# A change to a kernel

A Trainium2 kernel in raw Bass for eight cores. Each change is traced through the code before it is run; then its result is given, and at the end why.

## The inputs

From the reference program:

~~~python
kernel_name = 'mk_dlrm_tower_d1_rec_r8_3e640b'
~~~

The reference program's inputs, by name, type and shape, before any split over the cores:

~~~text
dense_ctx: float32 [2048, 16]
ids: int32 [2048, 32]
tbl_0: float32 [1250, 64]
tbl_1: float32 [1250, 64]
tbl_2: float32 [1000, 64]
tbl_3: float32 [12500, 64]
tbl_4: float32 [125000, 64]
tbl_5: float32 [1250, 64]
tbl_6: float32 [1000, 64]
tbl_7: float32 [1250, 64]
tbl_8: float32 [1250, 64]
tbl_9: float32 [125000, 64]
tbl_10: float32 [1000, 64]
tbl_11: float32 [12500, 64]
tbl_12: float32 [1000, 64]
tbl_13: float32 [1000, 64]
tbl_14: float32 [125000, 64]
tbl_15: float32 [1000, 64]
tbl_16: float32 [1000, 64]
tbl_17: float32 [12500, 64]
tbl_18: float32 [1250, 64]
tbl_19: float32 [1000, 64]
tbl_20: float32 [12500, 64]
tbl_21: float32 [1000, 64]
tbl_22: float32 [1250, 64]
tbl_23: float32 [1000, 64]
tbl_24: float32 [1000, 64]
tbl_25: float32 [1000, 64]
tbl_26: float32 [1250, 64]
tbl_27: float32 [1250, 64]
tbl_28: float32 [12500, 64]
tbl_29: float32 [12500, 64]
tbl_30: float32 [1000, 64]
tbl_31: float32 [1000, 64]
W_top1: float32 [512, 512]
b_top1: float32 [512]
W_top2: float32 [512, 256]
b_top2: float32 [256]
W_top3: float32 [256, 1]
L0_rec_kernel: float32 [64, 496, 64]
~~~

## The kernel

This version passes the check below.

~~~python
from contextlib import ExitStack
import numpy as np
import concourse.bass as bass
from concourse import mybir
F32 = mybir.dt.float32
I32 = mybir.dt.int32
U32 = mybir.dt.uint32
ALU = mybir.AluOpType
ACT = mybir.ActivationFunctionType
CORES = 8
BATCH, FIELDS, DIM, DENSE = 2048, 32, 64, 16
H1, H2 = 512, 256
N = BATCH // CORES
SUBS = N // 128
PAIRS = FIELDS * (FIELDS - 1) // 2
PHASES = FIELDS // 2
Z_BLOCKS = (PAIRS + DENSE) // 128
Z_BANKS = Z_BLOCKS // 2
H1_BLOCKS, H2_BLOCKS = H1 // 128, H2 // 128
T_SLOTS = 2
PROD_SLOTS = 8
LOOKUP_FIELDS = {0: (2, 6), 2: (10, 12), 4: (13, 15), 6: (16, 19)}
LOOKUP_PHASES = list(LOOKUP_FIELDS)
LOOKUP_ROWS, LOOKUP_CHUNKS = 1000, 8
LOOKUP_PARTITIONS = LOOKUP_ROWS // LOOKUP_CHUNKS
ORDER = [f for f in range(FIELDS) if all(f not in pair for pair in LOOKUP_FIELDS.values())]
for phase, pair in LOOKUP_FIELDS.items():
    ORDER[2 * phase:2 * phase] = pair
def pair_row(r, c):
    r, c = sorted((ORDER[r], ORDER[c]))
    return r * (FIELDS - 1) - r * (r - 1) // 2 + c - r - 1
def units_in_order():
    units = []
    for m in range(1, PHASES):
        left = list(range(m))
        if len(units) % 2:
            units.append((m, left.pop(min(1, m - 1))))
        if len(left) % 2:
            left = left[1:] + left[:1] if left[0] == 0 else left
        units += [(m, k) for k in left]
    return units
UNITS = units_in_order()
TAILS = PHASES // 2
K_COLS = len(UNITS) * 2 * DIM
def unit_col(m, k):
    return (m * (m - 1) // 2 + k) * 2 * DIM
def tail_col(t):
    return K_COLS + t * DIM
def plan():
    items = [(b[0], (a, b), None) for a, b in zip(UNITS[::2], UNITS[1::2])]
    half = max(i for i, item in enumerate(items) if item[0] <= PHASES // 2 - 1) + 1
    items.insert(half, (PHASES // 2 - 1, None, 0))
    items.append((PHASES - 1, None, 1))
    z_rows = [None] * (Z_BLOCKS * 128)
    for i, (_, units, group) in enumerate(items):
        bank, place = divmod(i // 2, 16)
        for q in range(4):
            row = 128 * (2 * bank + i % 2) + 32 * q + 2 * place
            if units is None:
                t = 4 * group + q
                z_rows[row] = pair_row(4 * t, 4 * t + 1)
                z_rows[row + 1] = pair_row(4 * t + 2, 4 * t + 3)
            else:
                m, k = units[q % 2]
                c = 2 * m + q // 2
                z_rows[row] = pair_row(2 * k, c)
                z_rows[row + 1] = pair_row(2 * k + 1, c)
    for j in range(2):
        for q in range(4):
            for e in range(2):
                z_rows[128 * (2 + j) + 32 * q + 30 + e] = PAIRS + 8 * j + 2 * q + e
    assert sorted(z_rows) == list(range(PAIRS + DENSE))
    return items, z_rows
HALVES = (slice(0, 64), slice(64, 128))
ITEM_LIST, Z_ROWS = plan()
ITEMS = len(ITEM_LIST)
FIRST_ITEM = [min(i for i, x in enumerate(ITEM_LIST) if x[0] >= m) for m in range(PHASES)]
POOL_ITEMS = [46, 50, 54]
H_AT = 50
def transpose_before(item):
    return [p for p in range(1, PHASES)
            if max(0, FIRST_ITEM[p] - (0 if p < 5 else 1 if p < 7 else 3 if p < 11 else 6)) == item]
def one_hots_before(item):
    chunks = [(n, j) for n in (2, 3) for j in range(LOOKUP_CHUNKS)]
    return chunks[4:][2 * item - 2:2 * item] if item else chunks[:4]
def by_vector(i):
    return i + 1 - sum(j <= i for j in POOL_ITEMS)
def wait_multiplied(engine, i, vector_sem, pool_sem):
    if i in POOL_ITEMS:
        engine.wait_ge(pool_sem, POOL_ITEMS.index(i) + 1)
    else:
        engine.wait_ge(vector_sem, by_vector(i))
def dlrm_tower(nc, ids, lookup_ids, lookup_rows, tables, k_phases, k_tails, w1, b1, w2, b2, w3, dense,
               sel_in, ident_in, y_out):
    ctx = ExitStack()
    with ctx:
        def sb(name, shape, dt=F32):
            return ctx.enter_context(nc.sbuf_tensor(name, shape, dt))
        def psum(name, shape):
            return ctx.enter_context(nc.psum_tensor(name, shape, F32))
        def sem(name):
            return ctx.enter_context(nc.semaphore(name))
        k_sb = sb("k_sb", [128, K_COLS + TAILS * DIM])
        idx = sb("idx", [128, PHASES * 2 * SUBS], I32)
        wanted = sb("wanted", [LOOKUP_PARTITIONS, len(LOOKUP_PHASES), 2, N], I32)
        row_of = sb("row_of", [LOOKUP_PARTITIONS, LOOKUP_CHUNKS])
        stage = sb("stage", [128, PHASES, SUBS, 2, DIM])
        looked_in = sb("looked_in", [LOOKUP_PARTITIONS, len(LOOKUP_PHASES), 2, LOOKUP_CHUNKS, DIM])
        e_t = sb("e_t", [128, PHASES, N])
        e_tail = sb("e_tail", [128, TAILS, N])
        prod = sb("prod", [128, PROD_SLOTS // 2, 4, 2, N])
        one_hot = [prod[0:LOOKUP_PARTITIONS, 2 * n:2 * n + 2].rearrange("p a q j n -> p (a q j) n").rearrange(
            "p (c f) n -> p c f n", f=2) for n in range(2)]
        one_hot += [k_sb[0:LOOKUP_PARTITIONS, unit_col(m, 0):unit_col(m, 0) + LOOKUP_CHUNKS * 2 * N].rearrange(
            "p (c f n) -> p c f n", c=LOOKUP_CHUNKS, f=2) for m in (13, 10)]
        t_sb = sb("t_sb", [128, 4, N])
        w1_sb = sb("w1_sb", [128, Z_BLOCKS, H1])
        w2_sb = sb("w2_sb", [128, H1_BLOCKS, H2])
        w3_sb = sb("w3_sb", [128, H2_BLOCKS])
        b1_sb = sb("b1_sb", [128, H1_BLOCKS])
        b2_sb = sb("b2_sb", [128, H2_BLOCKS])
        z_sb = sb("z_sb", [128, Z_BLOCKS, N])
        dense_sb = sb("dense_sb", [128, 2, N])
        h1_sb = sb("h1_sb", [128, H1_BLOCKS, N])
        h2_sb = sb("h2_sb", [128, H2_BLOCKS, N])
        y_sb = sb("y_sb", [1, N])
        sel = sb("sel", [128, 62])
        ident = sb("ident", [128, 128])
        t_ps = psum("t_ps", [128, T_SLOTS, 4, N])
        z_ps = psum("z_ps", [128, Z_BANKS, 2, N])
        e_ps = psum("e_ps", [128, 2, N])
        h1_ps = psum("h1_ps", [128, 2, N])
        ident_loaded = sem("ident_loaded")
        sel_loaded = sem("sel_loaded")
        idx_loaded = sem("idx_loaded")
        wanted_loaded = [sem(f"wanted_loaded{h}") for h in range(2)]
        lookups_loaded = [sem(f"lookups_loaded{p}") for p in LOOKUP_PHASES]
        one_hot_ready = sem("one_hot_ready")
        k_loaded = [sem(f"k_loaded{m}") for m in range(PHASES)]
        dense_zeroed = sem("dense_zeroed")
        dense_loaded = sem("dense_loaded")
        mlp_weights_loaded = sem("mlp_weights_loaded")
        gathered = [sem(f"gathered{p}") for p in range(PHASES)]
        transposed = sem("transposed")
        e_t_ready = sem("e_t_ready")
        e_tail_ready = sem("e_tail_ready")
        items_formed = sem("items_formed")
        items_multiplied = sem("items_multiplied")
        items_copied = sem("items_copied")
        pool_multiplied = sem("pool_multiplied")
        items_summed = sem("items_summed")
        z_stored = sem("z_stored")
        h1_formed = sem("h1_formed")
        h1_stored = sem("h1_stored")
        h2_formed = sem("h2_formed")
        h2_stored = sem("h2_stored")
        y_formed = sem("y_formed")
        y_stored = sem("y_stored")
        y_written = sem("y_written")
        def e_out(p):
            return (e_ps, h1_ps)[p % 2][:, 0, :]
        def prod_slot(i):
            return prod[:, i // 2 % (PROD_SLOTS // 2), :, i % 2, :]
        def by_pairs(chunks):
            return chunks.rearrange("p (a b) n -> p a b n", b=2)
        def rows_of(i):
            _, units, group = ITEM_LIST[i]
            if units is None:
                return by_pairs(e_tail[:, 4 * group:4 * group + 4, :])
            first, second = units[0][1], units[1][1]
            return e_t[:, first:second + 1:second - first, :].unsqueeze(1).to_broadcast([128, 2, 2, N])
        block = ctx.enter_context(nc.Block())
        @block.gpsimd
        def _(pool):
            nc.gpsimd.memset(dense_sb[:], 0.0).then_inc(dense_zeroed, 1)
            pool.wait_ge(idx_loaded, 16)
            for p in range(PHASES):
                if p in LOOKUP_PHASES:
                    continue
                for field in range(2):
                    for sub in range(SUBS):
                        column = (p * 2 + field) * SUBS + sub
                        pool.indirect_dma_start(
                            stage[:, p, sub, field, :], None, tables[2 * p + field],
                            bass.IndirectOffsetOnAxis(
                                ap=idx[:, column:column + 1].bitcast(U32), axis=0),
                        ).then_inc(gathered[p], 16)
                    if p > 1:
                        pool.wait_ge(gathered[p], (field + 1) * SUBS * 16)
            for n, i in enumerate(POOL_ITEMS):
                pool.wait_ge(items_summed, i // 2 * 2 - PROD_SLOTS + 2)
                pool.wait_ge(items_copied, n + 1)
                nc.gpsimd.tensor_tensor(
                    by_pairs(prod_slot(i)), by_pairs(t_sb[:]), rows_of(i), ALU.mult
                ).then_inc(pool_multiplied, 1)
        @block.sync
        def _(sp):
            def load_tables(n):
                for field in range(2):
                    sp.dma_start(looked_in[:, n, field], tables[2 * LOOKUP_PHASES[n] + field].rearrange(
                        "(p j) d -> p j d", j=LOOKUP_CHUNKS)).then_inc(lookups_loaded[n], 16)
            def load_k(m):
                sp.dma_start(k_sb[:, unit_col(m, 0):unit_col(m, m)], k_phases[m]
                             ).then_inc(k_loaded[m], 16)
            def load_wanted(h):
                sp.dma_start(wanted[:, 2 * h:2 * h + 2].rearrange("p l f n -> p (l f) n"),
                             lookup_ids[4 * h:4 * h + 4].unsqueeze(0).to_broadcast(
                                 [LOOKUP_PARTITIONS, 4, N])).then_inc(wanted_loaded[h], 16)
            sp.dma_start(idx[:], ids).then_inc(idx_loaded, 16)
            sp.dma_start(row_of[:], lookup_rows).then_inc(wanted_loaded[0], 16)
            load_wanted(0)
            load_tables(0)
            sp.dma_start(ident[:], ident_in).then_inc(ident_loaded, 16)
            load_tables(1)
            for m in range(1, 4):
                load_k(m)
            load_wanted(1)
            load_tables(2)
            load_k(4)
            sp.dma_start(sel[:], sel_in).then_inc(sel_loaded, 16)
            load_tables(3)
            for m in range(5, 7):
                load_k(m)
            sp.wait_ge(dense_zeroed, 1)
            for q in range(4):
                sp.dma_start(dense_sb[32 * q + 30:32 * q + 32], dense[q]).then_inc(dense_loaded, 16)
            for m in range(7, PHASES):
                sp.wait_ge(e_t_ready, m - 3)
                load_k(m)
                if m == 7:
                    sp.dma_start(k_sb[:, K_COLS:], k_tails).then_inc(k_loaded[0], 16)
            for to, source in ((w1_sb, w1), (w2_sb, w2), (w3_sb, w3), (b1_sb, b1), (b2_sb, b2)):
                sp.dma_start(to[:], source).then_inc(mlp_weights_loaded, 16)
        @block.tensor
        def _(pe):
            def transpose_phase(p):
                if p > 1:
                    pe.wait_ge(e_tail_ready, p - 1)
                if p in LOOKUP_PHASES:
                    look_up(p)
                    return
                pe.wait_ge(gathered[p], 2 * SUBS * 16)
                for sub in range(SUBS):
                    last = nc.tensor.transpose(e_out(p)[:, sub * 128:(sub + 1) * 128],
                                               stage[:, p, sub].rearrange("p f d -> p (f d)"), ident[:])
                last.then_inc(transposed, 1)
            def look_up(p):
                n = LOOKUP_PHASES.index(p)
                pe.wait_ge(lookups_loaded[n], 2 * 16)
                for j in range(LOOKUP_CHUNKS):
                    pe.wait_ge(one_hot_ready, n * LOOKUP_CHUNKS + j + 1)
                    for field, here in enumerate(HALVES):
                        last = nc.tensor.matmul(e_out(p)[here], looked_in[:, n, field, j],
                                                one_hot[n][:, j, field],
                                                start=j == 0, stop=j == LOOKUP_CHUNKS - 1)
                last.then_inc(transposed, 1)
            def form(i):
                phase, units, group = ITEM_LIST[i]
                slot = i % T_SLOTS
                pe.wait_ge(e_t_ready, phase + 1)
                if i >= T_SLOTS:
                    wait_multiplied(pe, i - T_SLOTS, items_multiplied, items_copied)
                if units is None:
                    pe.wait_ge(k_loaded[0], 16)
                    for q in range(4):
                        t = 4 * group + q
                        col = tail_col(t)
                        for odd, here in enumerate(HALVES):
                            rows, m = HALVES[1 - odd], 2 * t + odd
                            last = nc.tensor.matmul(t_ps[here, slot, q, :], k_sb[rows, col:col + DIM],
                                                    e_t[rows, m, :], start=q % 2 == 0, stop=q % 2 == 1)
                else:
                    for m in sorted({m for m, _ in units}):
                        pe.wait_ge(k_loaded[m], 16)
                    for b, (m, k) in enumerate(units):
                        col = unit_col(m, k)
                        for a, rows in enumerate(HALVES):
                            last = nc.tensor.matmul(t_ps[:, slot, 2 * a + b, :],
                                                    k_sb[rows, col:col + 2 * DIM], e_t[rows, m, :],
                                                    start=b == 0, stop=b == 1)
                last.then_inc(items_formed, 1)
            def sum_two(i):
                if i == 0:
                    pe.wait_ge(sel_loaded, 16)
                bank, place = divmod(i // 2, 16)
                selector = sel[:, 30 - 2 * place:62 - 2 * place]
                two = prod[:, i // 2 % (PROD_SLOTS // 2)]
                for j in range(2):
                    wait_multiplied(pe, i + j, items_multiplied, pool_multiplied)
                for q in range(4):
                    last = nc.tensor.matmul(z_ps[32 * q:32 * q + 32, bank], selector, two[:, q],
                                            start=place == 0, stop=place == 15 or i == ITEMS - 2)
                last.then_inc(items_summed, 2)
            def h1_out(n):
                return (h1_ps, e_ps)[n // 2][:, n % 2, :]
            def h1_step(n, b, starts):
                return nc.tensor.matmul(h1_out(n), w1_sb[:, b, n * 128:(n + 1) * 128], z_sb[:, b, :],
                                        start=starts and b == 0 and n % 2 == 0,
                                        stop=b == Z_BLOCKS - 1 and n % 2 == 1)
            def h1_first_half():
                pe.wait_ge(mlp_weights_loaded, 5 * 16)
                pe.wait_ge(z_stored, 2)
                pe.wait_ge(e_tail_ready, PHASES)
                for n in range(H1_BLOCKS):
                    for b in range(Z_BLOCKS // 2):
                        h1_step(n, b, True)
            def mlp_end():
                for b in range(Z_BLOCKS // 2, Z_BLOCKS):
                    pe.wait_ge(z_stored, b + 1)
                    for n in range(H1_BLOCKS):
                        last = h1_step(n, b, False)
                        if b == Z_BLOCKS - 1 and n % 2:
                            last.then_inc(h1_formed, 2)
                for b in range(H1_BLOCKS):
                    pe.wait_ge(h1_stored, b + 1)
                    for j in range(H2_BLOCKS):
                        last = nc.tensor.matmul(t_ps[:, 0, 2 * j, :], w2_sb[:, b, j * 128:(j + 1) * 128],
                                                h1_sb[:, b, :], start=b == 0, stop=b == H1_BLOCKS - 1)
                        if b == H1_BLOCKS - 1:
                            last.then_inc(h2_formed, 1)
                for j in range(H2_BLOCKS):
                    pe.wait_ge(h2_stored, j + 1)
                    last = nc.tensor.matmul(t_ps[0:1, 1, 0, :], w3_sb[:, j:j + 1], h2_sb[:, j, :],
                                            start=j == 0, stop=j == H2_BLOCKS - 1)
                last.then_inc(y_formed, 1)
            look_up(0)
            pe.wait_ge(ident_loaded, 16)
            for i in range(ITEMS):
                for p in transpose_before(i):
                    transpose_phase(p)
                if i == H_AT:
                    h1_first_half()
                form(i)
                if i % 2 and i > 1:
                    sum_two(i - 3)
            sum_two(ITEMS - 2)
            mlp_end()
        @block.vector
        def _(dve):
            def multiply(i):
                if i >= PROD_SLOTS:
                    dve.wait_ge(items_summed, i // 2 * 2 - PROD_SLOTS + 2)
                if ITEM_LIST[i][1] is None:
                    dve.wait_ge(e_tail_ready, ITEM_LIST[i][0] + 1)
                else:
                    dve.wait_ge(e_t_ready, ITEM_LIST[i][0] + 1)
                dve.wait_ge(items_formed, i + 1)
                nc.vector.tensor_tensor(
                    by_pairs(prod_slot(i)), by_pairs(t_ps[:, i % T_SLOTS]), rows_of(i), ALU.mult
                ).then_inc(items_multiplied, 1)
            def one_hot_chunk(n, j):
                for field in range(2):
                    last = nc.vector.tensor_scalar(one_hot[n][:, j, field], wanted[:, n, field],
                                                   row_of[:, j:j + 1], None, ALU.is_equal)
                last.then_inc(one_hot_ready, 1)
            dve.wait_ge(wanted_loaded[0], 2 * 16)
            for n in range(2):
                for j in range(LOOKUP_CHUNKS):
                    one_hot_chunk(n, j)
            dve.wait_ge(wanted_loaded[1], 16)
            for i in range(ITEMS):
                for n, j in one_hots_before(i):
                    one_hot_chunk(n, j)
                if i not in POOL_ITEMS:
                    multiply(i)
            dve.wait_ge(dense_loaded, 4 * 16)
            dve.wait_ge(items_summed, ITEMS)
            for j in range(2):
                nc.vector.tensor_tensor(z_sb[:, 2 + j, :], z_ps[:, 1, j, :], dense_sb[:, j, :], ALU.add
                                        ).then_inc(z_stored, 1)
        @block.scalar
        def _(act):
            def copy_phase(p):
                act.wait_ge(transposed, p + 1)
                nc.scalar.copy(e_t[:, p, :], e_out(p)).then_inc(e_t_ready, 1)
                here = HALVES[p % 2]
                nc.scalar.copy(e_tail[here, p // 2, :], e_out(p)[here]).then_inc(e_tail_ready, 1)
            def copy_item(i):
                n = POOL_ITEMS.index(i)
                act.wait_ge(items_formed, i + 1)
                if n > 0:
                    act.wait_ge(pool_multiplied, n)
                nc.scalar.copy(t_sb[:], t_ps[:, i % T_SLOTS]).then_inc(items_copied, 1)
            def store_first_bank():
                act.wait_ge(items_summed, 32)
                for j in range(2):
                    nc.scalar.copy(z_sb[:, j, :], z_ps[:, 0, j]).then_inc(z_stored, 1)
            def relu(to, source, bias):
                return nc.scalar.activation(to, source, ACT.Relu, bias=bias)
            copy_phase(0)
            for i in range(ITEMS):
                for p in transpose_before(i):
                    copy_phase(p)
                if i in POOL_ITEMS:
                    copy_item(i)
                if i == 35:
                    store_first_bank()
            for n in range(H1_BLOCKS):
                act.wait_ge(h1_formed, n + 1)
                relu(h1_sb[:, n, :], (h1_ps, e_ps)[n // 2][:, n % 2, :], b1_sb[:, n:n + 1]
                     ).then_inc(h1_stored, 1)
            for j in range(H2_BLOCKS):
                act.wait_ge(h2_formed, j + 1)
                relu(h2_sb[:, j, :], t_ps[:, 0, 2 * j, :], b2_sb[:, j:j + 1]).then_inc(h2_stored, 1)
            act.wait_ge(y_formed, 1)
            nc.scalar.copy(y_sb[:], t_ps[0:1, 1, 0, :]).then_inc(y_stored, 1)
            act.wait_ge(y_stored, 1)
            act.dma_start(y_out, y_sb[:]).then_inc(y_written, 16)
            act.wait_ge(y_written, 16)
def kernel(**inputs):
    from concourse.bass_utils import run_bass_kernel_spmd
    nc = bass.Bass("TRN2", target_bir_lowering=False)
    repeated, per_core = {}, {}
    def declare(name, shape, dtype):
        return nc.dram_tensor(name, shape, mybir.dt.from_np(dtype), kind="ExternalInput").ap()
    def give(name, array):
        repeated[name] = np.ascontiguousarray(array)
        return declare(name, array.shape, array.dtype)
    def give_split(name, array):
        per_core[name] = np.ascontiguousarray(array)
        return declare(name, array.shape[1:], array.dtype)
    ordered = np.asarray(inputs["ids"])[:, ORDER]
    ids = ordered.reshape(CORES, SUBS, 128, FIELDS)
    ids = give_split("ids_in", ids.transpose(0, 2, 3, 1).reshape(CORES, 128, FIELDS * SUBS))
    wanted = ordered[:, [2 * p + field for p in LOOKUP_PHASES for field in range(2)]]
    wanted = give_split("lookup_ids_in", wanted.reshape(CORES, N, -1).transpose(0, 2, 1))
    rows = np.arange(LOOKUP_ROWS, dtype=np.float32).reshape(LOOKUP_PARTITIONS, LOOKUP_CHUNKS)
    rows = give("lookup_rows_in", rows)
    dense = np.asarray(inputs["dense_ctx"]).reshape(CORES, N, 2, 4, 2)
    dense = give_split("dense_in", dense.transpose(0, 3, 4, 2, 1))
    tables = [give(f"table_{f}", np.asarray(inputs[f"tbl_{f}"])) for f in ORDER]
    k = np.asarray(inputs["L0_rec_kernel"])
    def weights(r, c):
        pair = k[:, pair_row(r, c), :]
        return pair if ORDER[r] < ORDER[c] else pair.T
    k_phases = [None]
    for m in range(1, PHASES):
        halves = [np.concatenate([weights(r, c) for r in range(2 * m)], axis=1) for c in (2 * m, 2 * m + 1)]
        k_phases.append(give(f"k{m}_in", np.concatenate(halves)))
    k_tails = give("k_tails_in", np.concatenate(
        [np.concatenate([weights(4 * t + 3, 4 * t + 2) for t in range(TAILS)], axis=1),
         np.concatenate([weights(4 * t, 4 * t + 1) for t in range(TAILS)], axis=1)]))
    w1 = give("w1_in", np.asarray(inputs["W_top1"])[Z_ROWS].reshape(Z_BLOCKS, 128, H1).transpose(1, 0, 2))
    b1 = give("b1_in", np.asarray(inputs["b_top1"]).reshape(H1_BLOCKS, 128).T)
    w2 = give("w2_in", np.asarray(inputs["W_top2"]).reshape(H1_BLOCKS, 128, H2).transpose(1, 0, 2))
    b2 = give("b2_in", np.asarray(inputs["b_top2"]).reshape(H2_BLOCKS, 128).T)
    w3 = give("w3_in", np.asarray(inputs["W_top3"]).reshape(H2_BLOCKS, 128).T)
    sel = np.zeros((128, 62), np.float32)
    sel[0:64, 30] = 1.0
    sel[64:128, 31] = 1.0
    sel = give("sel_in", sel)
    ident = give("ident_in", np.eye(128, dtype=np.float32))
    y = nc.dram_tensor("y_out", (1, N), F32, kind="ExternalOutput").ap()
    dlrm_tower(nc, ids, wanted, rows, tables, k_phases, k_tails, w1, b1, w2, b2, w3, dense, sel, ident, y)
    in_maps = [{**repeated, **{name: a[core] for name, a in per_core.items()}} for core in range(CORES)]
    result = run_bass_kernel_spmd(nc, in_maps, core_ids=list(range(CORES)))
    return np.concatenate([result.results[core]["y_out"].reshape(N, 1) for core in range(CORES)])
~~~

## The check

Each version is built for the chip and then run in the instruction-level simulator with its race detector on. The run must end, and the outputs must be finite and agree with the reference within bounds. A version can fail by a data race, a semaphore race, a deadlock, NaN or inf, wrong values, a read of memory that it has not written, or a refusal by the build. The simulator fills memory that was never written with NaN and refuses most reads of bytes that still belong to an earlier tile.

## Change 1, to the kernel above

~~~diff
--- before.py
+++ after.py
@@ -75,14 +75,16 @@
 ITEM_LIST, Z_ROWS = plan()
 ITEMS = len(ITEM_LIST)
 FIRST_ITEM = [min(i for i, x in enumerate(ITEM_LIST) if x[0] >= m) for m in range(PHASES)]
-POOL_ITEMS = [46, 50, 54]
+POOL_ITEMS = [50, 54, 58]
 H_AT = 50
 def transpose_before(item):
     return [p for p in range(1, PHASES)
-            if max(0, FIRST_ITEM[p] - (0 if p < 5 else 1 if p < 7 else 3 if p < 11 else 6)) == item]
+            if max(0, FIRST_ITEM[p] - (0 if p < 5 else 1 if p < 8 else 2)) == item]
 def one_hots_before(item):
     chunks = [(n, j) for n in (2, 3) for j in range(LOOKUP_CHUNKS)]
     return chunks[4:][2 * item - 2:2 * item] if item else chunks[:4]
+def gather_after(p, field):
+    return 4 + (2 * (p - 8) + field) * 11 // 4
 def by_vector(i):
     return i + 1 - sum(j <= i for j in POOL_ITEMS)
 def wait_multiplied(engine, i, vector_sem, pool_sem):
@@ -133,7 +135,8 @@
         ident_loaded = sem("ident_loaded")
         sel_loaded = sem("sel_loaded")
         idx_loaded = sem("idx_loaded")
-        wanted_loaded = [sem(f"wanted_loaded{h}") for h in range(2)]
+        rows_loaded = sem("rows_loaded")
+        wanted_loaded = [sem(f"wanted_loaded{p}") for p in LOOKUP_PHASES]
         lookups_loaded = [sem(f"lookups_loaded{p}") for p in LOOKUP_PHASES]
         one_hot_ready = sem("one_hot_ready")
         k_loaded = [sem(f"k_loaded{m}") for m in range(PHASES)]
@@ -169,6 +172,13 @@
                 return by_pairs(e_tail[:, 4 * group:4 * group + 4, :])
             first, second = units[0][1], units[1][1]
             return e_t[:, first:second + 1:second - first, :].unsqueeze(1).to_broadcast([128, 2, 2, N])
+        def load_wanted(engine, n):
+            engine.dma_start(wanted[:, n], lookup_ids[2 * n:2 * n + 2].unsqueeze(0).to_broadcast(
+                [LOOKUP_PARTITIONS, 2, N])).then_inc(wanted_loaded[n], 16)
+        def load_tables(engine, n):
+            for field in range(2):
+                engine.dma_start(looked_in[:, n, field], tables[2 * LOOKUP_PHASES[n] + field].rearrange(
+                    "(p j) d -> p j d", j=LOOKUP_CHUNKS)).then_inc(lookups_loaded[n], 16)
         block = ctx.enter_context(nc.Block())
         @block.gpsimd
         def _(pool):
@@ -178,6 +188,10 @@
                 if p in LOOKUP_PHASES:
                     continue
                 for field in range(2):
+                    if p >= 8:
+                        pool.wait_ge(items_formed, gather_after(p, field))
+                    elif p >= 5:
+                        pool.wait_ge(e_t_ready, p - 3 + field)
                     for sub in range(SUBS):
                         column = (p * 2 + field) * SUBS + sub
                         pool.indirect_dma_start(
@@ -185,8 +199,6 @@
                             bass.IndirectOffsetOnAxis(
                                 ap=idx[:, column:column + 1].bitcast(U32), axis=0),
                         ).then_inc(gathered[p], 16)
-                    if p > 1:
-                        pool.wait_ge(gathered[p], (field + 1) * SUBS * 16)
             for n, i in enumerate(POOL_ITEMS):
                 pool.wait_ge(items_summed, i // 2 * 2 - PROD_SLOTS + 2)
                 pool.wait_ge(items_copied, n + 1)
@@ -195,30 +207,22 @@
                 ).then_inc(pool_multiplied, 1)
         @block.sync
         def _(sp):
-            def load_tables(n):
-                for field in range(2):
-                    sp.dma_start(looked_in[:, n, field], tables[2 * LOOKUP_PHASES[n] + field].rearrange(
-                        "(p j) d -> p j d", j=LOOKUP_CHUNKS)).then_inc(lookups_loaded[n], 16)
             def load_k(m):
                 sp.dma_start(k_sb[:, unit_col(m, 0):unit_col(m, m)], k_phases[m]
                              ).then_inc(k_loaded[m], 16)
-            def load_wanted(h):
-                sp.dma_start(wanted[:, 2 * h:2 * h + 2].rearrange("p l f n -> p (l f) n"),
-                             lookup_ids[4 * h:4 * h + 4].unsqueeze(0).to_broadcast(
-                                 [LOOKUP_PARTITIONS, 4, N])).then_inc(wanted_loaded[h], 16)
             sp.dma_start(idx[:], ids).then_inc(idx_loaded, 16)
-            sp.dma_start(row_of[:], lookup_rows).then_inc(wanted_loaded[0], 16)
-            load_wanted(0)
-            load_tables(0)
+            sp.dma_start(row_of[:], lookup_rows).then_inc(rows_loaded, 16)
+            load_wanted(sp, 0)
+            load_wanted(sp, 1)
             sp.dma_start(ident[:], ident_in).then_inc(ident_loaded, 16)
-            load_tables(1)
             for m in range(1, 4):
                 load_k(m)
-            load_wanted(1)
-            load_tables(2)
+            load_wanted(sp, 2)
+            load_tables(sp, 2)
             load_k(4)
             sp.dma_start(sel[:], sel_in).then_inc(sel_loaded, 16)
-            load_tables(3)
+            load_wanted(sp, 3)
+            load_tables(sp, 3)
             for m in range(5, 7):
                 load_k(m)
             sp.wait_ge(dense_zeroed, 1)
@@ -353,11 +357,13 @@
                     last = nc.vector.tensor_scalar(one_hot[n][:, j, field], wanted[:, n, field],
                                                    row_of[:, j:j + 1], None, ALU.is_equal)
                 last.then_inc(one_hot_ready, 1)
-            dve.wait_ge(wanted_loaded[0], 2 * 16)
+            dve.wait_ge(rows_loaded, 16)
             for n in range(2):
+                dve.wait_ge(wanted_loaded[n], 16)
                 for j in range(LOOKUP_CHUNKS):
                     one_hot_chunk(n, j)
-            dve.wait_ge(wanted_loaded[1], 16)
+            for n in range(2, 4):
+                dve.wait_ge(wanted_loaded[n], 16)
             for i in range(ITEMS):
                 for n, j in one_hots_before(i):
                     one_hot_chunk(n, j)
@@ -387,6 +393,10 @@
                     nc.scalar.copy(z_sb[:, j, :], z_ps[:, 0, j]).then_inc(z_stored, 1)
             def relu(to, source, bias):
                 return nc.scalar.activation(to, source, ACT.Relu, bias=bias)
+            load_tables(act, 0)
+            load_tables(act, 1)
+            act.wait_ge(rows_loaded, 16)
+            nc.scalar.copy(y_sb[:, 0:1], row_of[0:1, 0:1])
             copy_phase(0)
             for i in range(ITEMS):
                 for p in transpose_before(i):
~~~

### Trace

1. The diff, hunk by hunk.
   - `POOL_ITEMS` goes from [46, 50, 54] to [50, 54, 58]. This touches `t_sb`, `prod`, `items_copied`, `pool_multiplied` and `items_multiplied`.
   - `transpose_before` offsets become 0 (p<5), 1 (p<8) and 2 (the rest). This moves `transpose_phase` on PE and `copy_phase` on ACT. `H_AT = 50` stays.
   - `gather_after` is new.
   - `wanted_loaded` becomes four semaphores, and `rows_loaded` is added.
   - `load_wanted` and `load_tables` take an engine. `wanted` is loaded per lookup phase.
   - Pool gathers wait on `items_formed` or `e_t_ready`. The waits on `gathered[p]` leave Pool.
   - Sync loads are reordered. The loads of `looked_in` 0 and 1 move to ACT.
   - Vector waits `rows_loaded`, then each `wanted_loaded[n]`.
   - ACT gains two table loads, a wait and a copy of `row_of[0:1, 0:1]` into `y_sb[:, 0:1]`.

2. Pool items. There are 1+2+...+15 = 120 units, so 60 pairs, and two tail items make `ITEMS` 62. Prod groups for items 50, 54 and 58 are 25%4=1, 27%4=3 and 29%4=1. Is the old product summed before the overwrite? `pool.wait_ge(items_summed, i // 2 * 2 - PROD_SLOTS + 2)` gives 44, 48 and 52. 44 means pair 42/43, the previous user of group 1, is summed. 52 covers pair 50/51 before item 58. `t_sb` is guarded by `if n > 0: act.wait_ge(pool_multiplied, n)`. Before form(52), PE takes `items_copied` >= 1 through `wait_multiplied`. The counts agree.

3. Where do the transposes land? `FIRST_ITEM[p]` is the first item whose second unit has m >= p. The units before phase p number p(p-1)/2. `units_in_order` keeps all m units of each phase, only reordered. The pairs with m <= 7 are 28 units, which is 14 items, so the first tail item is inserted at 14 and later pairs shift by one.
   - p=8: 28 units before, pair 14, item 15, transposed before item 13.
   - p=9: 36, item 19, before 17.
   - p=10: 45, pair 22, item 23, before 21.
   - p=11: 55, item 28, before 26.
   - p=12: 66, item 34, before 32.
   - p=13: 78, item 40, before 38.
   - p=14: 91, pair 45, item 46, before 44.
   - p=15: 105 units before, an odd count. Unit 105 is the second of pair 52, so it is item 53, transposed before item 53-2 = 51.

4. Do the new Pool waits allow those transposes? `4 + (2 * (p - 8) + field) * 11 // 4`, last field: p=8 gives 6 (against 13), p=9 12 (17), p=10 17 (21), p=11 23 (26), p=12 28 (32), p=13 34 (38), p=14 39 (44), p=15 45 (51). Each wait needs fewer formed items than PE forms before that transpose. For p=5 and 7, `e_t_ready` is awaited at 2, 3 and 4, 5, all of which come from earlier phases. This pacing does not block by itself.

5. Does losing `pool.wait_ge(gathered[p], ...)` leave a partial count? Each p has four gathers of 16 on its own semaphore, and PE waits `2 * SUBS * 16` = 64, the full total. The Trainium skill (DMA: Bandwidth & Descriptors) says only the full count means that everything has landed; 64 is that count. The `stage` regions are distinct. Closed.

6. PSUM at transposes. `pe.wait_ge(e_tail_ready, p - 1)` orders phase p behind both copies of phase p-2 in the same bank. It is independent of the offsets. Closed.

7. What else relies on the transpose positions? In PE's loop, `transpose_before(i)` runs first, then `if i == H_AT: h1_first_half()`, then `form(i)`. That function contains `pe.wait_ge(e_tail_ready, PHASES)`, which is 16, and writes `h1_ps` and `e_ps`. Are all 16 tail copies reachable when i is 50?
   - `e_tail_ready` is incremented once per `copy_phase`, for phases 0 to 15.
   - `copy_phase(15)` begins with `act.wait_ge(transposed, 16)`.
   - The sixteenth `transposed` increment is issued by `transpose_phase(15)` on PE, at i = 51 by step 3.
   - At i = 50 PE has issued phases 0 to 14 only, so `transposed` is at most 15 and `e_tail_ready` at most 15.
   
   PE waits at item 50 for 16, and the instruction that would lead to it is later in PE's own stream. With the old offset of 6, phase 15 fell at 47, before 50.

8. Could the arithmetic be off by one? The last tail item, at 61, has phase 15, and the inserted item has phase 7, so neither makes `FIRST_ITEM[15]` smaller. Pair 51 holds units 102 and 103, both m=14. Pair 52 holds unit 104 (m=14) and unit 105 (m=15), and `b[0]` of that pair is 15. Its index is 52+1 = 53. The result 51 > 50 stands.

9. ACT is also caught. At i=50 it runs `copy_item(50)`, waiting `items_formed` >= 51, and form(50) is behind `h1_first_half`. Vector stops waiting for item 51, and Sync's waits (at most `e_t_ready` >= 12) are already met. No other engine increments `transposed` or `e_tail_ready`. No release exists.

10. Do earlier points block or race first?
    - `store_first_bank` at i=35 waits `items_summed` 32, reached by sum_two(30) at PE item 33. The next phase, 13, is at 38, so PE does not need ACT's phase copy before that.
    - `wanted` is [125, 4, 2, 256]. `wanted[:, n]` takes two rows of `lookup_ids`, and Vector waits both the rows and each n before reading.
    - `looked_in` 0 and 1 are awaited by PE at 32.
    - `row_of` is awaited at 16 before the ACT copy.
    - The write to `y_sb[:, 0:1]` precedes the final copy on ACT's queue, which the Trainium skill (PSUM page) calls strict FIFO. The final copy also waits `y_formed`, which lies downstream of `e_t_ready` increments that follow the small copy on ACT. Ordered.
    - The one-hots in `k_sb` at 5760..9856 and 9984..14080 are overwritten from load_k(10) and load_k(13) on, behind `e_t_ready` 7 and 10 at the least, after phases 6 and 4 were read. Closed.

11. Ranking: the only fault found is PE at item 50 waiting for the sixteenth tail copy, whose transpose PE would issue only at item 51. It holds on every schedule, and no race or illegal operand was found before it. The forecast is a deadlock.

Verdict before the run: it deadlocks (chance of passing: 2 in 100).

### Result

The version deadlocked.

~~~text
DeadlockException: Deadlock detected!
simulate(): machine quiescent with 5 timeline(s) still parked — deadlock:
  Core 0: ACT waits for PE, PE waits for ACT.
  Core 0: ACT is stuck at I-1406 (EventSemaphore, just before kernel.py:389): items_formed (Sem151) is 50 and must be >= 51. PE I-892 (Matmult, kernel.py:282) would add 1, but comes 15 instructions after I-877, where PE is stuck; 11 more instructions would add to it.
  Core 0: PE is stuck at I-877 (EventSemaphore, just before kernel.py:301): e_tail_ready (Sem150) is 15 and must be >= 16. ACT I-1410 (TensorCopy, kernel.py:383) would add 1, but comes 4 instructions after I-1406, where ACT is stuck.
  Core 0: SP is stuck at I-1446 (EventSemaphore, just after kernel.py:237): barrier_Pool_Activation_PE_DVE_SP_release (Sem97) is 0 and must be >= 1. PL I-1449 (EventSemaphore) would add 4, but comes 11 instructions after I-165, where PL is stuck.
  Core 0: PL is stuck at I-165 (EventSemaphore, just before kernel.py:205): items_copied (Sem153) is 0 and must be >= 1. ACT I-1407 (TensorCopy, kernel.py:389) would add 1, but comes 1 instruction after I-1406, where ACT is stuck; 2 more instructions would add to it.
  Core 0: DVE is stuck at I-1312 (EventSemaphore, just before kernel.py:352): items_formed (Sem151) is 50 and must be >= 52. PE I-892 (Matmult, kernel.py:282) would add 1, but comes 15 instructions after I-877, where PE is stuck; 11 more instructions would add to it.
~~~

## Trying a fix

Step 7 found it: PE I-877 holds `e_tail_ready` at 15 of 16, ACT I-1406 holds `items_formed` at 50 of 51. A repair must place `h1_first_half` after phase 15's transpose at item 51; moving `H_AT` keeps the change's transpose offsets and Pool items.

~~~diff
--- before.py
+++ after.py
@@ -77,5 +77,5 @@
 FIRST_ITEM = [min(i for i, x in enumerate(ITEM_LIST) if x[0] >= m) for m in range(PHASES)]
 POOL_ITEMS = [50, 54, 58]
-H_AT = 50
+H_AT = 52
 def transpose_before(item):
     return [p for p in range(1, PHASES)
~~~

At item 52 PE has issued form(50) and the phase 15 transpose, so ACT can pass `copy_item(50)` and raise `e_tail_ready` to 16. form(50) and form(51) no longer stand behind the wait. Both PSUM banks are free by then, and `z_stored` 2 and the weight loads need nothing later. The Pool counts 44, 48 and 52 stay reachable. A race in the new gathers or loads, hidden by the deadlock, is the remaining risk, and a small one. Chance of passing: 92 in 100.

The patched version passed the check.

The run confirms that the wait in `h1_first_half` can be met at item 52, and it shows no race in the new gathers or loads; the patched version was not run on a chip. The patch cures the fault and keeps every hunk of the change. It gives up the place of the first half of layer 1 ahead of `form(50)` and `form(51)`. `H_AT = 51` would also do, because `transpose_before(i)` is handled before the test of `H_AT`. The try said that a repair must place `h1_first_half` after item 51's transpose, but the transpose could move instead: an offset of 3 for phase 15 puts it at item 50, ahead of the test of `H_AT` on PE and of `copy_item(50)` on ACT; this was not run.

## Why change 1 failed

The rule comes from the code: each engine runs its stream in order, so a semaphore wait cannot be met by an increment that depends on a later instruction of the same engine. Before the change, offset 6 put phase 15 before item 47, ahead of `H_AT = 50`. A chip would hang on the same unsatisfiable wait, a cause that the Trainium skill's debugging page lists; this was not run.

The trace in hindsight. The forecast of a deadlock was right. Step 7 decided it, step 8 holds on the item index, and step 9 added the ACT half of the cycle. The message also bears out step 9 on the other engines: DVE is stopped at item 51, and SP is past its load waits and at the end barrier. The patched version changes `H_AT` alone, so its pass shows that the new Pool pacing, the removed `gathered` waits, the moved loads and the early `y_sb` write satisfy the check as they stand. No second fault was named.

To carry over. When a change moves the points where an in-order engine issues phases, recompute the item index of each phase that a wait of the same engine counts on, and check that the phase is issued before that wait in the engine's stream. Here the wait counts on all phases and stands at the fixed index `H_AT`.
